# A change to a kernel

A Trainium2 kernel in raw Bass. Each change is traced through the code before it is run; then its result is given, and at the end why.

## The inputs

From the reference program:

~~~python
kernel_name = 'mk_vit_tower_d1_tok_img1024_r4_8304e5'
~~~

The reference program's inputs, by name, type and shape:

~~~text
x: float32 [32, 3, 128, 128]
L0_tok_W: float32 [768, 256]
L0_attn_W_qkv: float32 [256, 3072]
L0_attn_W_out: float32 [1024, 256]
L0_ffn_ln1_g: float32 [256]
L0_ffn_ln1_b: float32 [256]
L0_ffn_ln2_g: float32 [256]
L0_ffn_ln2_b: float32 [256]
L0_ffn_wq: float32 [256, 256]
L0_ffn_bq: float32 [256]
L0_ffn_wk: float32 [256, 256]
L0_ffn_bk: float32 [256]
L0_ffn_wv: float32 [256, 256]
L0_ffn_bv: float32 [256]
L0_ffn_wo: float32 [256, 256]
L0_ffn_bo: float32 [256]
L0_ffn_gate_w: float32 [256, 8]
L0_ffn_gate_b: float32 [8]
L0_ffn_w1: float32 [8, 256, 1024]
L0_ffn_b1: float32 [8, 1024]
L0_ffn_w2: float32 [8, 1024, 256]
L0_ffn_b2: float32 [8, 256]
~~~

## The kernel

This version passes the check below. Parts that the changes do not touch are left out, as marked.

~~~python
from contextlib import ExitStack
import concourse.bass as bass
from concourse import mybir
from concourse.alu_op_type import AluOpType as ALU
F32 = mybir.dt.float32
I32 = mybir.dt.int32
U32 = mybir.dt.uint32
ACT = mybir.ActivationFunctionType
AX_X = mybir.AxisListType.X
P = 128
IMAGES, CHANNELS, IMG, PATCH = 32, 3, 128, 16
GRID = IMG // PATCH
TOKENS = GRID * GRID
HID = 256
KH = HID // P
FEATURES = CHANNELS * PATCH * PATCH
FT = FEATURES // P
GROUP = 4
GROUPS = IMAGES // GROUP
GT = GROUP * TOKENS
FOLD = FEATURES // TOKENS
BANDS = GROUP * CHANNELS * GRID
FEATURE_LOADS = 16 * 2 * GROUP * CHANNELS
TILES = IMAGES * TOKENS // P
HEADS, D1, D2 = 16, 64, 16
PAIRS = HEADS // 2
HD = HEADS * D1
KO = HD // P
EXPERTS, FFN = 8, 1024
KF = FFN // P
# ... lines 31 to 33 left out
NOBODY = 2 * IMAGES * TOKENS
COLUMNS = {"ln1_g": 0, "ln1_b": 2, "ln2_g": 4, "ln2_b": 6, "bq": 8, "bk": 10, "bv": 12, "b1": 14}
ROWS = 14 + EXPERTS * KF
class Part:
    PHASES = {"start": "n", "first": "cn", "body": "cfn", "final": "cf", "last": "f"}
    def __init__(self, kind, i=None):
        self.kind = kind
        self.i = i
        phases = self.PHASES[kind]
        at = {"start": -1, "first": 0, "body": None if i is None else i + 1, "final": GROUPS - 1, "last": GROUPS}[kind]
        self.c = at if "c" in phases else None
        self.f = at - 1 if "f" in phases else None
        self.n = at + 1 if "n" in phases else None
class Ring:
    def __init__(self, nc, ctx, name, uses):
# ... lines 49 to 51 left out
        self.uses = {kind: [u for u in uses if u[1] in phases] for kind, phases in Part.PHASES.items()}
# ... lines 53 to 58 left out
    def _before(self, part, b, which):
        start, first, body, final = (self._count(kind, b)[which] for kind in ("start", "first", "body", "final"))
        return {
# ... lines 62 to 65 left out
            "last": start + first + (GROUPS - 2) * body + final,
# ... lines 67 to 70 left out
    def bank(self, part, step):
        return self.banks[self._where(part.kind, step) % 2]
# ... lines 73 to 76 left out
    def wait_full(self, engine, part, step):
        engine.wait_ge(self.full[self._where(part.kind, step) % 2], self._at(part, step, 0, 1))
    def wait_read(self, engine, part, step):
        engine.wait_ge(self.emptied[self._where(part.kind, step) % 2], self._at(part, step, 1, 1))
    def wait_read_in_previous(self, engine, part, step):
        tails = set()
        for kind in {"body": ("first", "body"), "final": ("body",), "last": ("final",)}[part.kind]:
            n = self._where(kind, step)
            tails.add((n % 2, self._count(kind, n % 2)[1] - self._count(kind, n % 2, n + 1)[1]))
# ... lines 86 to 89 left out
    def emptied_of(self, part, step):
        return self.emptied[self._where(part.kind, step) % 2]
def vit_tower(nc, x, tok_w, qkv_w, out_w, ln1_g, ln1_b, ln2_g, ln2_b, wq, bq, wk, bk, wv, bv, wo, bo,
              gate_w, gate_b, w1, b1, w2, b2, out):
    ctx = ExitStack()
    with ctx:
        def sb(name, shape, dt=F32, where=ctx):
            return where.enter_context(nc.sbuf_tensor(name, shape, dt))
        def sem(name):
            return ctx.enter_context(nc.semaphore(name))
        slot_rows = nc.dram_tensor("slot_rows", [SLOT_TILES * P, KEPT], F32, kind="Internal").ap()
        kept_all = sb("kept_all", [P, TILES, KEPT])
        logits_all = sb("logits_all", [P, TILES, EXPERTS])
        bo_row = sb("bo_row", [P, HID])
        gate_b_row = sb("gate_b_row", [P, EXPERTS])
        columns = sb("columns", [P, ROWS])
# ... lines 106 to 112 stand in the diff
        wait_carrier_pool = sb("wait_carrier_pool", [P, 4])
        iota_expert = sb("iota_expert", [P, EXPERTS])
        iota_tile = sb("iota_tile", [P, SLOT_TILES])
        iota_128 = sb("iota_128", [P, TILES])
        slot_of = sb("slot_of", [P, TILES], U32)
        expert_of = sb("expert_of", [P, SLOT_TILES], I32)
        def column(name, k, rows=slice(0, P)):
            return columns[rows, COLUMNS[name] + k:COLUMNS[name] + k + 1]
        tower = ExitStack()
        images_here = ExitStack()
        image_rows = sb("image_rows", [BANDS, PATCH, IMG], where=images_here)
        patch_rows = sb("patch_rows", [BANDS, GRID, PATCH, PATCH], where=images_here)
        images_here.close()
# ... lines 126 to 132 stand in the diff
        v_w = sb("v_w", [P, KH, HD], where=tower)
        out_w_sb = sb("out_w_sb", [P, KO, HID], where=tower)
# ... lines 135 to 154 stand in the diff
        u_bo = sb("u_bo", [P, 2, HID], where=tower)
        z1 = sb("z1", [P, 2, HID], where=tower)
        z2 = z1
        hnT = sb("hnT", [P, KH, GT], where=tower)
        hn2T = hnT
        fq = sb("fq", [P, KH, GT], where=tower)
        fkT = sb("fkT", [P, KH, GT], where=tower)
        fv_heads = sb("fv_heads", [P, 2, HEADS, 2 * D2], where=tower)
        fprobsT = sb("fprobsT", [P, HEADS, P], where=tower)
        vectors_here = ExitStack()
        vector_rows = sb("vector_rows", [ROWS, P], where=vectors_here)
        vectors_here.close()
        foT = sb("foT", [P, 2, KH, P], where=tower)
        x2 = sb("x2", [P, 2, HID], where=tower)
        small = {}
        for n in ("a", "u", "1", "2"):
            small[n] = (sb(f"stats_{n}", [P, 2, 6], where=tower), sb(f"moments_{n}", [P, 2, 2], where=tower),
                        sb(f"var_eps_{n}", [P, 2], where=tower), sb(f"rstd_{n}", [P, 2], where=tower))
        soft = {}
        for n in ("c", "f"):
            soft[n] = tuple(sb(f"{what}_{n}", [P, GROUP, PAIRS], where=tower) for what in ("max", "sum", "rsum"))
        tower.close()
        experts = ExitStack()
        expert_w = sb("expert_w", [P, EXPERTS, KH * FFN + KF * HID], where=experts)
# ... lines 179 to 202 left out
        turn = Ring(nc, ctx, "turn", [
# ... lines 204 to 206 left out
        proj = Ring(nc, ctx, "proj", [
            ("qk0", "c", 1), ("qk1", "c", 1), ("qk2", "c", 1), ("qk3", "c", 1), ("fqk0", "f", 1), ("fqk1", "f", 1),
            ("fv0", "f", 1), ("fv1", "f", 1), ("qk4", "c", 1), ("qk5", "c", 1), ("qk6", "c", 1), ("qk7", "c", 1), ("v00", "c", 1),
            ("v01", "c", 1), ("v10", "c", 1), ("v11", "c", 1), ("wo0", "f", 1), ("wo1", "f", 1), ("out0", "c", 1),
            ("gate0", "f", 1), ("gate1", "f", 1), ("tok0", "n", 1), ("tok1", "n", 1), ("out1", "c", 1)])
        score = Ring(nc, ctx, "score", [("fs0", "f", 1), ("fs1", "f", 1), ("fs2", "f", 1), ("fs3", "f", 1),
# ... lines 213 to 215 left out
        consts_made = sem("consts_made")
# ... lines 217 to 222 left out
        qkv_sorted = sem("qkv_sorted")
# ... lines 224 to 227 left out
        blocks_zero = sem("blocks_zero")
# ... lines 229 to 237 left out
        fq_heads_ready = sem("fq_heads_ready")
        softmax = {n: {s: sem(f"softmax_{n}_{s}") for s in ("max", "exp", "sum", "rsum", "probs")}
                   for n in ("c", "f")}
        residual_kept = sem("residual_kept")
# ... lines 242 to 264 left out
        expert_w1 = expert_w[:, :, 0:KH * FFN].rearrange("p e (k f) -> p e k f", k=KH)
        expert_w2 = expert_w[:, :, KH * FFN:].rearrange("p e (c h) -> p e c h", c=KF)
        by_token = features[:, 1:1 + GROUP * FEATURES].rearrange("p (n a) -> p n a", a=FOLD)
        def patches_of(n, half):
            at = n * PATCH * PATCH + 1 - half
            return (features[half * TOKENS:(half + 1) * TOKENS, at:at + PATCH * PATCH],
# ... lines 271 to 276 stand in the diff
            return per_group(FEATURE_LOADS, group, FEATURE_LOADS - FEATURE_LOADS // GROUP)
        block = ctx.enter_context(nc.Block())
        @block.sync
        def _(sync):
            def load_images(g):
                src = x[bass.ds(g * GROUP, GROUP)].rearrange("b c (i r) w -> (b c i) r w", i=GRID)
                sync.dma_start(image_rows[:], src).then_inc(image_landed, 16)
            def load_features(g, channels):
                sync.wait_ge(patch_rows_ready, g + 1)
                for n in channels:
                    for half in range(2):
                        sync.dma_start(*patches_of(n, half)).then_inc(features_landed, 16)
# ... lines 289 to 292 left out
            load_features(0, range((GROUP - 1) * CHANNELS))
            sync.dma_start(out_w_sb[:], out_w.rearrange("(c p) h -> p c h", p=P)).then_inc(out_w_landed, 16)
            def next_group(g):
                sync.wait_ge(image_used, g)
                load_images(g)
                load_features(g, range(GROUP * CHANNELS))
            next_group(1)
            sync.wait_ge(empty_row_made, 2)
            sync.dma_start(slot_rows.rearrange("(s p) h -> p s h", p=P),
                           empty_row[:].unsqueeze(1).broadcast_to([P, SLOT_TILES, KEPT])).then_inc(slots_cleared, 16)
            with sync.Fori(2, GROUPS) as g:
                next_group(g)
            def load_expert(e):
                sync.dma_start(expert_w1[:, e], w1[e].rearrange("(k p) f -> p k f", p=P))\
                    .then_inc(expert_landed[e], 16)
# ... lines 308 to 315 stand in the diff
            def load_slot_tile(s, buffer):
                sync.dma_start(slot_in[:, buffer], slot_rows[bass.ds(s * P, P), :]).then_inc(slot_in_landed[buffer], 16)
            def next_slot_tile(s, buffer):
                sync.wait_ge(slot_inT_full, s + 1)
                sync.wait_ge(slot_based, s + 1)
# ... lines 321 to 325 left out
            load_expert(EXPERTS - 1)
            with sync.Fori(0, (SLOT_TILES - 3) // 2) as pair:
                next_slot_tile(2 * pair, 0)
                next_slot_tile(2 * pair + 1, 1)
            next_slot_tile(SLOT_TILES - 3, 0)
        @block.gpsimd
# ... lines 332 to 338 stand in the diff
            pool.iota(iota_expert[:], pattern=[[1, EXPERTS]], base=0, channel_multiplier=0,
                      allow_small_or_imprecise_dtypes=True)
            pool.iota(iota_tile[:], pattern=[[1, SLOT_TILES]], base=0, channel_multiplier=0,
                      allow_small_or_imprecise_dtypes=True)
            pool.iota(iota_128[:], pattern=[[P, TILES]], base=0, channel_multiplier=0,
                      allow_small_or_imprecise_dtypes=True).then_inc(consts_made, 1)
            pool.wait_ge(consts_made, 1)
            pool.affine_select(out=identity[:], in_=identity[:], compare_op=ALU.not_equal, fill=1.0, base=0,
# ... lines 347 to 357 stand in the diff
            pool.memset(empty_row[:, 2 * HID:], float(NOBODY)).then_inc(empty_row_made, 1)
            pool.memset(fprobsT[:], 0.0)
            pool.memset(fv_heads[:], 0.0).then_inc(fv_heads_zero, 1)
            pool.wait_ge(patch_rows_ready, 1)
            for n in range((GROUP - 1) * CHANNELS, GROUP * CHANNELS):
                for half in range(2):
                    pool.dma_start(*patches_of(n, half)).then_inc(last_image_landed, 16)
            pool.wait_ge(qkv_landed, 32)
# ... lines 366 to 372 stand in the diff
                pool.wait_ge(norm[n]["moments"], per_group(2, group, 2))
                pool.tensor_tensor(var_eps[:], moments[:, :, 1], eps[:], ALU.add).then_inc(norm[n]["var_eps"], 1)
                pool.wait_ge(norm[n]["var_eps"], per_group(1, group, 1))
                pool.tensor_tensor(rstd[:], var_eps[:], minus_half[:], ALU.pow).then_inc(norm[n]["rstd"], 1)
            def scale_probs(n, tile, b, group):
                pool.wait_ge(softmax[n]["rsum"], per_group(GROUP, group, b + 1))
                rows = of_image(tile, b)
                pool.tensor_tensor(rows, rows, soft[n][2][:, b].unsqueeze(2).broadcast_to([P, PAIRS, TOKENS]),
                                   ALU.mult).then_inc(softmax[n]["probs"], 1)
            def bo_to_u(part):
                pool.wait_ge(norm["u"]["out"], per_group(2, part.f, 2))
                for j in range(2):
                    pool.tensor_tensor(u_bo[:, j], u[:, j], bo_row[:], ALU.add).then_inc(u_bo_ready, 1)
            def queries_by_head(part, images):
# ... lines 387 to 400 stand in the diff
                    pool.tensor_tensor(kept_all[:, bass.ds(part.f * 2 + j, 1), HID:2 * HID], h2[:, j:j + 1], x2[:, j:j + 1],
                                       ALU.add)\
                        .then_inc(residual_kept, 1)
            def keep_normed(part):
                for j in range(2):
                    pool.wait_ge(norm["2"]["out"], per_group(2, part.f, j + 1))
                    pool.tensor_copy(kept_all[:, bass.ds(part.f * 2 + j, 1), 0:HID], z2[:, j:j + 1]).then_inc(normed_kept, 1)
            def work(part):
# ... lines 409 to 419 left out
                if c is not None:
                    for b in range(GROUP):
# ... lines 422 to 428 left out
            work(Part("start"))
            for name, src in (("ln1_g", ln1_g), ("ln1_b", ln1_b), ("ln2_g", ln2_g), ("ln2_b", ln2_b),
                              ("bq", bq), ("bk", bk), ("bv", bv)):
                pool.dma_start(vector_rows[COLUMNS[name]:COLUMNS[name] + KH],
                               src.rearrange("(k p) -> k p", p=P)).then_inc(vectors_landed, 16)
# ... lines 434 to 437 left out
            for tile, src in ((wq_sb, wq), (wk_sb, wk), (wv_sb, wv), (wo_sb, wo), (gate_w_sb, gate_w)):
                pool.dma_start(tile[:], src.rearrange("(k p) h -> p k h", p=P)).then_inc(small_w_landed, 16)
            pool.wait_ge(rows_landed, 32)
            work(Part("first"))
            pool.wait_ge(slots_cleared, 16)
            with pool.Fori(0, GROUPS - 2) as i:
                work(Part("body", i))
            work(Part("final"))
            work(Part("last"))
# ... lines 447 to 457 left out
            def base(s, buffer, pair):
                e = pool.value_load(expert_of[0:1, bass.ds(s, 1)], min_val=0, max_val=EXPERTS - 1)
                pool.wait_ge(slot_in_landed[buffer], (pair + 1) * 16)
                pool.tensor_tensor(slot_base[:, buffer], slot_in[:, buffer, HID:2 * HID], b2_rows[:, bass.ds(e * HID, HID)],
                                   ALU.add)
                pool.tensor_copy(slot_token[:, buffer:buffer + 1], slot_in[:, buffer, 2 * HID:]).then_inc(slot_based, 1)
            def store(s, buffer):
                pool.wait_ge(slot_based, s + 1)
                pool.wait_ge(slot_out_ready, s + 1)
                pool.tensor_tensor(wait_carrier_pool[:, buffer:buffer + 1], eps[:, 0:1], eps[:, 0:1], ALU.add)
                pool.indirect_dma_start(out=out_rows,
                                        out_offset=bass.IndirectOffsetOnAxis(ap=slot_token[:, buffer:buffer + 1], axis=0),
                                        in_=slot_out[:], in_offset=None, bounds_check=IMAGES * TOKENS - 1,
                                        oob_is_err=False).then_inc(slot_out_stored, 16)
            pool.wait_ge(b2_landed, 16)
            base(0, 0, 0)
            pool.wait_ge(expert_landed[EXPERTS - 1], 32)
            pool.sem_inc(experts_resident, 1)
            base(1, 1, 0)
            store(0, 0)
            def slot_tile(s, buffer, pair):
                pool.wait_ge(slot_out_stored, 16 * s)
                pool.tensor_tensor(wait_carrier_pool[:, 2 + buffer:3 + buffer], eps[:, 0:1], eps[:, 0:1], ALU.add)
                base(s + 1, 1 - buffer, pair + 1)
# ... lines 482 to 489 left out
        def _(dve):
# ... lines 491 to 497 left out
            def normed(n, dst, src, group):
                dve.wait_ge(norm[n]["rstd"], per_group(1, group, 1))
                for j in range(2):
                    dve.tensor_scalar(dst[:, j], src[:, j], small[n][1][:, j, 0:1], small[n][3][:, j:j + 1],
                                      ALU.subtract, ALU.mult).then_inc(norm[n]["out"], 1)
            def minus_max(n, tile, b, part, step, group):
                score.wait_full(dve, part, step)
                scores = score.bank(part, step)[:].rearrange("p (h t) -> p h t", h=PAIRS)
                dve.tensor_reduce(soft[n][0][:, b], scores, AX_X, ALU.max).then_inc(softmax[n]["max"], 1)
                dve.wait_ge(softmax[n]["max"], per_group(GROUP, group, b + 1))
                dve.tensor_tensor(of_image(tile, b), scores,
                                  soft[n][0][:, b].unsqueeze(2).broadcast_to([P, PAIRS, TOKENS]), ALU.subtract)\
                    .then_inc(score.emptied_of(part, step), 1)
            def row_sums(n, tile, b, group):
                dve.wait_ge(softmax[n]["exp"], per_group(GROUP, group, b + 1))
                dve.tensor_reduce(soft[n][1][:, b], of_image(tile, b), AX_X, ALU.add)\
                    .then_inc(softmax[n]["sum"], 1)
                dve.wait_ge(softmax[n]["sum"], per_group(GROUP, group, b + 1))
                dve.reciprocal(soft[n][2][:, b], soft[n][1][:, b]).then_inc(softmax[n]["rsum"], 1)
            def from_ring(ring, part, step, dst, src):
                ring.wait_full(dve, part, step)
                dve.tensor_copy(dst, src(ring.bank(part, step))).then_inc(ring.emptied_of(part, step), 1)
# ... lines 520 to 527 stand in the diff
                dve.tensor_copy(patch_rows[:], image_rows[:].rearrange("p r (j w) -> p j r w", j=GRID))\
                    .then_inc(patch_rows_ready, 1)
            def qk_out(part, m):
# ... lines 531 to 540 stand in the diff
                dve.tensor_tensor(h2[:, j], proj.bank(part, f"out{j}")[:, 0:HID], h2[:, j], ALU.add)\
                    .then_inc(proj.emptied_of(part, f"out{j}"), 1)
            def work(part):
                c, f, n = part.c, part.f, part.n
                if f is not None:
                    proj.wait_read_in_previous(dve, part, "out1")
# ... lines 547 to 562 left out
                if f is not None:
                    proj.wait_full(dve, part, "fqk1")
                    bank = proj.bank(part, "fqk1")
                    dve.tensor_scalar(fq[:, 1], bank[:, 0:GT], column("bq", 1), None, ALU.add)
                    dve.tensor_scalar(fkT[:, 1], bank[:, GT:2 * GT], column("bk", 1), None, ALU.add)\
                        .then_inc(proj.emptied_of(part, "fqk1"), 1)
# ... lines 569 to 580 left out
                if f is not None:
                    odd_image_blocks(part, ("fpT00", "fpT01"), fprobsT)
                    minus_max("f", fprobs, 2, part, "fs2", f)
                    minus_max("f", fprobs, 3, part, "fs3", f)
# ... lines 585 to 602 left out
                if f is not None:
                    mix.wait_full(dve, part, "fo1")
                    for k in range(KH):
                        ins = dve.tensor_scalar(foT[:, 1, k], mix.bank(part, "fo1")[:, k * P:(k + 1) * P], column("bv", k),
                                                None, ALU.add)
                    ins.then_inc(mix.emptied_of(part, "fo1"), 1)
# ... lines 609 to 611 left out
                if f is not None:
                    for j in range(2):
                        dve.wait_ge(u_bo_ready, per_group(2, f, j + 1))
                        proj.wait_full(dve, part, f"wo{j}")
                        dve.tensor_tensor(x2[:, j], proj.bank(part, f"wo{j}")[:, 0:HID], u_bo[:, j], ALU.add)\
                            .then_inc(proj.emptied_of(part, f"wo{j}"), 1)
# ... lines 618 to 629 left out
                if f is not None:
                    for j in range(2):
                        proj.wait_full(dve, part, f"gate{j}")
                        dve.tensor_tensor(logits_all[:, bass.ds(f * 2 + j, 1)],
                                          proj.bank(part, f"gate{j}")[:, 0:EXPERTS].unsqueeze(1),
                                          gate_b_row[:].unsqueeze(1), ALU.add)\
                            .then_inc(proj.emptied_of(part, f"gate{j}"), 1)
# ... lines 637 to 644 left out
                    normed("a", z, h1, n)
                if c is not None:
                    h2_out(part, 1)
            by_patch(0)
            dve.wait_ge(qkv_landed, 32)
            by_kind = qkv_raw[:].rearrange("p k (m c s) -> p k s m c", m=PAIRS, s=3)
# ... lines 651 to 660 stand in the diff
            dve.wait_ge(rows_landed, 32)
            dve.wait_ge(columns_ready, 1)
            with dve.Fori(0, GROUPS - 2) as i:
                work(Part("body", i))
            work(Part("final"))
            work(Part("last"))
# ... lines 667 to 671 left out
            last = Part("last")
            for j in range(2):
                proj.wait_read(dve, last, f"gate{j}")
            dve.wait_ge(normed_kept, TILES)
            by_tile = [P, TILES, EXPERTS]
            ranks_of = iota_expert[:].unsqueeze(1).broadcast_to(by_tile)
            then(dve.tensor_reduce(r_max[:], logits_all[:], AX_X, ALU.max))
            then(dve.tensor_tensor(r_cand[:], logits_all[:], r_max[:].unsqueeze(2).broadcast_to(by_tile), ALU.is_lt))
            then(dve.scalar_tensor_tensor(r_cand[:], r_cand[:], float(EXPERTS), ranks_of, ALU.mult, ALU.add))
            then(dve.tensor_reduce(r_first[:], r_cand[:], AX_X, ALU.min))
            dve.tensor_tensor(chosen[:].rearrange("p e t -> p t e"), r_first[:].unsqueeze(2).broadcast_to(by_tile),
                              ranks_of, ALU.is_equal).then_inc(chosen_ready, 1)
            dve.wait_ge(ranks_ready, 2)
            ranks = score.banks[0][:, 0:EXPERTS * TILES].rearrange("p (e t) -> p e t", e=EXPERTS)
            totals = score.banks[1][:, 0:EXPERTS * TILES]
            totals_3d = totals.rearrange("p (e t) -> p e t", e=EXPERTS)
            flat = lambda tile: tile[:].rearrange("p e t -> p (e t)")
            then(dve.tensor_tensor_scan(flat(r_incl), ones[:], totals, 0.0, ALU.mult, ALU.add))
            then(dve.tensor_tensor(r_excl[:], r_incl[:], totals_3d, ALU.subtract))
            then(dve.tensor_reduce(r_count[:], totals_3d, AX_X, ALU.add))
            by_expert = [P, EXPERTS, TILES]
            then(dve.tensor_tensor(r_work[:], r_count[:].unsqueeze(2).broadcast_to(by_expert),
                                   iota_128[:].unsqueeze(1).broadcast_to(by_expert), ALU.is_gt))
            then(dve.tensor_reduce(r_tiles[:], r_work[:], AX_X, ALU.add))
            then(dve.tensor_tensor_scan(r_end[:], ones[:, 0:EXPERTS], r_tiles[:], 0.0, ALU.mult, ALU.add))
            then(dve.tensor_tensor(r_shift[:], r_end[:], r_tiles[:], ALU.subtract))
            then(dve.scalar_tensor_tensor(r_shift[:], r_shift[:], float(P), r_excl[:, :, 0], ALU.mult, ALU.subtract))
            then(dve.tensor_tensor(r_work[:], ranks, r_excl[:], ALU.add))
            then(dve.tensor_tensor(r_work[:], r_work[:], r_shift[:].unsqueeze(2).broadcast_to(by_expert), ALU.add))
            then(dve.tensor_tensor(r_work[:], r_work[:], chosen[:], ALU.mult))
            then(dve.tensor_reduce(r_slot[:], r_work[:].rearrange("p e t -> p t e"), AX_X, ALU.add))
            dve.tensor_copy(slot_of[:], r_slot[:]).then_inc(slots_ready, 1)
            by_slot = [P, SLOT_TILES, EXPERTS - 1]
            then(dve.tensor_tensor(r_ended[:], iota_tile[:].unsqueeze(2).broadcast_to(by_slot),
                                   r_end[:, 0:EXPERTS - 1].unsqueeze(1).broadcast_to(by_slot), ALU.is_ge))
            then(dve.tensor_reduce(r_expert[:], r_ended[:], AX_X, ALU.add))
# ... lines 708 to 711 left out
            def rows_in(s):
                turn_bank = turn.banks[0]
                dve.wait_ge(slot_inT_full, s + 1)
                for k in range(KH):
                    ins = dve.tensor_scalar(slot_inT[:, k], turn_bank[:, k * P:(k + 1) * P], column("ln2_g", k),
                                            column("ln2_b", k), ALU.mult, ALU.add)
# ... lines 718 to 723 left out
            def midT_half(s):
                dve.wait_ge(midT_full[1], s + 1)
                dve.wait_ge(b1_ready, s + 1)
                for n in range(KF // 2):
                    c = KF // 2 + n
                    ins = dve.tensor_scalar(midT[:, c], score.banks[1][:, n * P:(n + 1) * P], b1_now[:, c:c + 1], 0.0,
                                            ALU.add, ALU.max)
                ins.then_inc(midT_ready[1], 1)
            def rows_out(s, buffer, first=False):
# ... lines 733 to 736 left out
                dve.tensor_tensor(slot_out[:], mix.banks[0][:, 0:HID], slot_base[:, buffer], ALU.add)\
# ... lines 738 to 759 left out
        def _(act):
            def from_ring(ring, part, step, dst, src):
                ring.wait_full(act, part, step)
                act.activation(dst, src(ring.bank(part, step)), ACT.Copy).then_inc(ring.emptied_of(part, step), 1)
            def exps(n, tile, b, part, step, scale):
                score.wait_read(act, part, step)
                act.activation(of_image(tile, b), of_image(tile, b), ACT.Exp, scale=scale).then_inc(softmax[n]["exp"], 1)
# ... lines 767 to 784 stand in the diff
                    for j in range(2):
                        from_ring(turn, part, f"zT{j}", zT[:, :, j * P:(j + 1) * P],
                                  lambda bank: bank[:, 0:HID].rearrange("p (k t) -> p k t", k=KH))
                    qk_out(part, 0)
                    qk_out(part, 2)
                if f is not None:
                    turn.wait_full(act, part, "hnT")
                    for k in range(KH):
                        ins = act.activation(hnT[:, k], turn.bank(part, "hnT")[:, k * GT:(k + 1) * GT], ACT.Identity,
                                             scale=column("ln1_g", k), bias=column("ln1_b", k))
                    ins.then_inc(turn.emptied_of(part, "hnT"), 1)
                    proj.wait_full(act, part, "fqk0")
                    bank = proj.bank(part, "fqk0")
                    act.activation(fq[:, 0], bank[:, 0:GT], ACT.Identity, bias=column("bq", 0))
                    act.activation(fkT[:, 0], bank[:, GT:2 * GT], ACT.Identity, bias=column("bk", 0))\
                        .then_inc(proj.emptied_of(part, "fqk0"), 1)
                    for j in range(2):
                        proj.wait_full(act, part, f"fv{j}")
                        by_pair = proj.bank(part, f"fv{j}")[:, 0:HID].rearrange("p (g s d) -> p g s d", s=2, d=D2)
                        pairs = fv_heads[:, j].rearrange("p (g s) (r d) -> p g s r d", s=2, d=D2)
                        for side in range(2):
                            ins = act.activation(pairs[:, :, side, side], by_pair[:, :, side], ACT.Copy)
                        ins.then_inc(proj.emptied_of(part, f"fv{j}"), 1)
                if c is not None:
                    qk_out(part, 4)
                if f is not None:
                    exps("f", fprobs, 0, part, "fs0", D2 ** -0.5)
                if c is not None:
                    qk_out(part, 6)
                if f is not None:
                    exps("f", fprobs, 1, part, "fs1", D2 ** -0.5)
                if c is not None:
                    from_ring(proj, part, "v00", v_sb[:, 0, 0:512], lambda bank: bank[:])
                if f is not None:
                    even_image_blocks(part, ("fpT00", "fpT01"), fprobsT)
                    exps("f", fprobs, 2, part, "fs2", D2 ** -0.5)
                    exps("f", fprobs, 3, part, "fs3", D2 ** -0.5)
                if c is not None:
                    exps("c", probs, 0, part, "s0", D1 ** -0.5)
                    exps("c", probs, 1, part, "s1", D1 ** -0.5)
                if f is not None:
# ... lines 826 to 829 left out
                    ins.then_inc(mix.emptied_of(part, "fo0"), 1)
# ... lines 831 to 834 left out
                if c is not None:
                    exps("c", probs, 2, part, "s2", D1 ** -0.5)
                    exps("c", probs, 3, part, "s3", D1 ** -0.5)
# ... lines 838 to 841 left out
                if f is not None:
                    turn.wait_full(act, part, "z2T")
                    for k in range(KH):
                        ins = act.activation(hn2T[:, k], turn.bank(part, "z2T")[:, k * GT:(k + 1) * GT], ACT.Identity,
                                             scale=column("ln2_g", k), bias=column("ln2_b", k))
                    ins.then_inc(turn.emptied_of(part, "z2T"), 1)
                if c is not None:
                    if f is not None:
                        act.wait_ge(residual_kept, per_group(2, f, 2))
                    act.activation(h2[:], h1[:], ACT.Copy).then_inc(h1_moved, 1)
                    from_ring(mix, part, "o10", oT[:, 1, 0:KO // 2], lambda bank: bank[:].rearrange("p (a t) -> p a t", t=P))
                if n is not None:
                    if c is not None:
                        act.wait_ge(h1_moved, per_group(1, c, 1))
                    from_ring(proj, part, "tok0", h1[:, 0], lambda bank: bank[:, 0:HID])
            act.wait_ge(qkv_landed, 32)
            by_kind = qkv_raw[:].rearrange("p k (m c s) -> p k s m c", m=PAIRS, s=3)
# ... lines 859 to 865 stand in the diff
            with act.Fori(0, GROUPS - 2) as i:
                work(Part("body", i))
            work(Part("final"))
            work(Part("last"))
            def mid_half(s):
                act.wait_ge(mid_full[0], s + 1)
                act.activation(mid[:, 0:512], proj.banks[0][:], ACT.Copy).then_inc(mid_ready[0], 1)
            def midT_half(s):
                act.wait_ge(midT_full[0], s + 1)
                act.wait_ge(b1_ready, s + 1)
                for c in range(KF // 2):
                    ins = act.activation(midT[:, c], score.banks[0][:, c * P:(c + 1) * P], ACT.Relu, bias=b1_now[:, c:c + 1])
# ... lines 878 to 881 left out
                mid_half(s + 1)
            midT_half(SLOT_TILES - 1)
        @block.tensor
        def _(pe):
            def group_of(out_ap, pairs):
# ... lines 887 to 892 stand in the diff
                pe.wait_ge(features_landed, features_of(part.n))
                for j in range(2):
                    proj.wait_empty(pe, part, f"tok{j}")
                    group_of(proj.bank(part, f"tok{j}")[:, 0:HID],
                             [(by_token[:, j * P:(j + 1) * P, 2 * t], tok_w_sb[:, t]) for t in range(FT)])\
                        .then_inc(proj.full_of(part, f"tok{j}"), 1)
            def turn_rows(part, step, rows, ready, count):
                turn.wait_empty(pe, part, step)
                for j in range(2):
                    pe.wait_ge(ready, per_group(2, count, j + 1))
                    for k in range(KH):
                        ins = pe.transpose(turn.bank(part, step)[:, k * GT + j * P:k * GT + (j + 1) * P],
                                           rows[:, j, k * P:(k + 1) * P], identity[:])
                ins.then_inc(turn.full_of(part, step), 1)
            def turn_z(part):
                for j in range(2):
                    pe.wait_ge(norm["a"]["out"], per_group(2, part.c, j + 1))
                    turn.wait_empty(pe, part, f"zT{j}")
                    for k in range(KH):
                        ins = pe.transpose(turn.bank(part, f"zT{j}")[:, k * P:(k + 1) * P], z[:, j, k * P:(k + 1) * P],
                                           identity[:])
                        if (j, k) == (0, 0):
                            ins.then_inc(image_used, 1)
                    ins.then_inc(turn.full_of(part, f"zT{j}"), 1)
            def qk(part, m):
                step = f"qk{m}"
                if m == 0:
                    for j in range(2):
                        turn.wait_read(pe, part, f"zT{j}")
                proj.wait_empty(pe, part, step)
                for s in range(2):
                    ins = group_of(proj.bank(part, step)[:, s * GT:(s + 1) * GT],
                                   [(qk_w[:, k, m, s], zT[:, k]) for k in range(KH)])
                ins.then_inc(proj.full_of(part, step), 1)
            def values(part, j):
                for half in range(2):
                    step = f"v{j}{half}"
                    proj.wait_empty(pe, part, step)
                    for k in range(KH):
                        ins = pe.matmul(proj.bank(part, step)[:], zT[:, k, j * P:(j + 1) * P],
                                        v_w[:, k, half * 512:(half + 1) * 512], start=(k == 0), stop=(k == KH - 1))
                    ins.then_inc(proj.full_of(part, step), 1)
            def scores(part, b):
                if b == 0:
                    proj.wait_read(pe, part, "qk6")
# ... lines 938 to 957 stand in the diff
                for g in range(2):
                    step = f"{'f' if n == 'f' else ''}pT{j}{g}"
                    turn.wait_empty(pe, part, step)
                    for q in range(4):
                        m = 4 * g + q
                        ins = pe.transpose(turn.bank(part, step)[:, q * P:(q + 1) * P],
                                           tile[:, j, m].rearrange("p b t -> p (b t)"), identity[:])
                    ins.then_inc(turn.full_of(part, step), 1)
            def mix_values(part, j):
                for g in range(2):
                    turn.wait_read(pe, part, f"pT{j}{g}")
                    proj.wait_read(pe, part, f"v{j}{g}")
                for g in range(2):
                    step = f"o{j}{g}"
                    mix.wait_empty(pe, part, step)
                    for n in range(8):
                        h = 8 * g + n
                        rows = slice(h % 2 * D1, (h % 2 + 1) * D1)
                        ins = pe.matmul(mix.bank(part, step)[rows, n // 2 * P:(n // 2 + 1) * P],
                                        v_sb[:, j, h * D1:(h + 1) * D1], probsT[:, h], start=True, stop=True)
                    ins.then_inc(mix.full_of(part, step), 1)
            def fmix_values(part, j):
                for g in range(2):
                    turn.wait_read(pe, part, f"fpT{j}{g}")
# ... lines 982 to 984 left out
                for h in range(HEADS):
                    k, at = divmod(h * D2, P)
                    at -= at % (2 * D2)
                    ins = pe.matmul(mix.bank(part, step)[at:at + 2 * D2, k * P:(k + 1) * P], fv_heads[:, j, h],
# ... lines 989 to 1001 left out
            def fqkv(part):
                turn.wait_read(pe, part, "hnT")
                for m in range(KH):
                    proj.wait_empty(pe, part, f"fqk{m}")
                    for s, weights in enumerate((wq_sb, wk_sb)):
                        ins = group_of(proj.bank(part, f"fqk{m}")[:, s * GT:(s + 1) * GT],
                                       [(weights[:, k, m * P:(m + 1) * P], hnT[:, k]) for k in range(KH)])
                    ins.then_inc(proj.full_of(part, f"fqk{m}"), 1)
                for j in range(2):
                    proj.wait_empty(pe, part, f"fv{j}")
                    group_of(proj.bank(part, f"fv{j}")[:, 0:HID],
                             [(hnT[:, k, j * P:(j + 1) * P], wv_sb[:, k]) for k in range(KH)])\
                        .then_inc(proj.full_of(part, f"fv{j}"), 1)
            def gate(part):
                turn.wait_read(pe, part, "z2T")
# ... lines 1017 to 1021 left out
            def work(part):
# ... lines 1023 to 1081 left out
                    turn_rows(part, "z2T", z2, norm["2"]["out"], f)
                if c is not None:
                    mix_values(part, 1)
                if f is not None:
                    gate(part)
                if n is not None:
# ... lines 1088 to 1094 stand in the diff
            first = Part("first")
            work(first)
            for g in range(2):
                turn.wait_read(pe, first, f"pT1{g}")
            pe.wait_ge(vectors_landed, 128)
            pe.transpose(turn.banks[0][:, 0:ROWS], vector_rows[:], identity[0:ROWS, 0:ROWS]).then_inc(columns_turned, 1)
            pe.wait_ge(columns_ready, 1)
            pe.wait_ge(small_w_landed, 80)
            with pe.Fori(0, GROUPS - 2) as i:
                work(Part("body", i))
            work(Part("final"))
            work(Part("last"))
            pe.wait_ge(chosen_ready, 1)
            flat = chosen[:].rearrange("p e t -> p (e t)")
            pe.matmul(score.banks[0][:, 0:EXPERTS * TILES], earlier[:], flat, start=True, stop=True).then_inc(ranks_ready, 1)
            pe.matmul(score.banks[1][:, 0:EXPERTS * TILES], ones[:], flat, start=True, stop=True).then_inc(ranks_ready, 1)
# ... lines 1111 to 1113 left out
            def turn_in(s, buffer, pair):
                pe.wait_ge(slot_in_landed[buffer], (pair + 1) * 16)
                for k in range(KH):
                    ins = pe.transpose(turn.banks[0][:, k * P:(k + 1) * P], slot_in[:, buffer, k * P:(k + 1) * P],
                                       identity[:])
                ins.then_inc(slot_inT_full, 1)
            def up(s, e):
                pe.wait_ge(experts_resident, e + 1)
                pe.wait_ge(slot_inT_ready, s + 1)
                for half in range(2):
                    group_of(proj.banks[half][:],
                             [(slot_inT[:, k], expert_w[:, bass.ds(e, 1), k * FFN + half * 512:k * FFN + (half + 1) * 512])
                              for k in range(KH)]).then_inc(mid_full[half], 1)
            def turn_mid(s):
                for half in range(2):
                    pe.wait_ge(mid_ready[half], s + 1)
                    for n in range(KF // 2):
                        at = (half * KF // 2 + n) * P
                        ins = pe.transpose(score.banks[half][:, n * P:(n + 1) * P], mid[:, at:at + P], identity[:])
                    ins.then_inc(midT_full[half], 1)
            def down(s, e):
                for half in range(2):
                    pe.wait_ge(midT_ready[half], s + 1)
# ... lines 1137 to 1159 left out
def kernel(**inputs):
# ... lines 1161 to 1169 left out
    args.append(nc.dram_tensor("tower_out", (IMAGES, TOKENS, HID), F32, kind="ExternalOutput").ap())
# ... lines 1171 to 1173 left out
~~~

## The check

Each version is built for the chip and then run in the instruction-level simulator with its race detector on. The run must end, and the outputs must be finite and agree with the reference within bounds. A version can fail by a data race, a semaphore race, a deadlock, NaN or inf, wrong values, a read of memory that it has not written, or a refusal by the build. The simulator fills memory that was never written with NaN and refuses most reads of bytes that still belong to an earlier tile.

## Change 1, to the kernel above

~~~diff
--- before.py
+++ after.py
@@ -106,7 +106,8 @@
         identity = sb("identity", [P, P])
         earlier = sb("earlier", [P, P])
         ones = sb("ones", [P, P])
-        head_mask = sb("head_mask", [P, HEADS // KH])
+        head_of = sb("head_of", [P, HEADS // KH])
+        head_mask = sb("head_mask", [P, HEADS // KH // 2])
         minus_half = sb("minus_half", [P, 2])
         eps = sb("eps", [P, 2])
         wait_carrier = sb("wait_carrier", [P, 1])
@@ -126,7 +127,6 @@
         oT = sb("oT", [P, 2, KO, P], where=tower)
         probs = sb("probs", [P, 2, PAIRS, 2, TOKENS], where=tower)
         features = sb("features", [P, GROUP * FEATURES + 2], where=tower)
-        kT = sb("kT", [P, PAIRS, GT], where=tower)
         v_sb = sb("v_sb", [P, 2, HD], where=tower)
         tok_w_sb = sb("tok_w_sb", [P, FT, HID], where=tower)
         qk_w = sb("qk_w", [P, KH, PAIRS, 2, P], where=tower)
@@ -135,20 +135,20 @@
         raw_here = ExitStack()
         qkv_raw = sb("qkv_raw", [P, KH, 3 * HD], where=raw_here)
         raw_here.close()
-        q_diag = sb("q_diag", [P, PAIRS, GROUP, P], where=tower)
+        qkT = sb("qkT", [P, PAIRS, 2, GT], where=tower)
         probsT = sb("probsT", [P, HEADS, P], where=tower)
         h1 = sb("h1", [P, 2, HID], where=tower)
         z = sb("z", [P, 2, HID], where=tower)
         zT = sb("zT", [P, KH, GT], where=tower)
+        wq_sb = sb("wq_sb", [P, KH, HID], where=tower)
+        wk_sb = sb("wk_sb", [P, KH, HID], where=tower)
+        wv_sb = sb("wv_sb", [P, KH, HID], where=tower)
         h2 = sb("h2", [P, 2, HID], where=tower)
         fprobs = sb("fprobs", [P, 2, PAIRS, 2, TOKENS], where=tower)
         empty_here = ExitStack()
         empty_row = sb("empty_row", [P, KEPT], where=empty_here)
         empty_here.close()
-        fq_heads = sb("fq_heads", [P, 2, KH, HEADS // KH, TOKENS], where=tower)
-        wq_sb = sb("wq_sb", [P, KH, HID], where=tower)
-        wk_sb = sb("wk_sb", [P, KH, HID], where=tower)
-        wv_sb = sb("wv_sb", [P, KH, HID], where=tower)
+        fq_heads = sb("fq_heads", [P, GROUP, KH, HEADS // KH // 2, TOKENS], where=tower)
         wo_sb = sb("wo_sb", [P, KH, HID], where=tower)
         gate_w_sb = sb("gate_w_sb", [P, KH, EXPERTS], where=tower)
         u = sb("u", [P, 2, HID], where=tower)
@@ -271,6 +271,9 @@
                     patch_rows[n * GRID:(n + 1) * GRID].rearrange("p j r w -> p j (r w)"))
         def of_image(tile, b):
             return tile[:, b // 2, :, b % 2]
+        def heads_of(tile, step):
+            order = "p (g s m) t -> p g m s t" if step.startswith("f") else "p (g m s) t -> p g m s t"
+            return tile[:].rearrange(order, g=2, m=4)
         def per_group(per, group, done):
             return group * per + done
         def features_of(group):
@@ -308,8 +311,10 @@
                 sync.dma_start(expert_w2[:, e], w2[e].rearrange("(c p) h -> p c h", p=P))\
                     .then_inc(expert_landed[e], 16)
             proj.wait_read(sync, Part("final"), "out1")
-            for e in range(EXPERTS - 1):
+            for e in range(EXPERTS - 2):
                 load_expert(e)
+            proj.wait_read(sync, Part("last"), "fv1")
+            load_expert(EXPERTS - 2)
             for j in range(2):
                 proj.wait_read(sync, Part("last"), f"gate{j}")
             sync.wait_ge(normed_kept, TILES)
@@ -332,7 +337,7 @@
         def _(pool):
             pool.memset(identity[:], 0.0)
             pool.memset(earlier[:], 1.0)
-            pool.memset(head_mask[:], 1.0)
+            pool.memset(head_of[:], 1.0)
             pool.memset(minus_half[:], -0.5)
             pool.memset(eps[:], EPS)
             pool.memset(ones[:], 1.0)
@@ -347,11 +352,14 @@
                                pattern=[[-1, P]], channel_multiplier=1)
             pool.affine_select(out=earlier[:], in_=earlier[:], compare_op=ALU.is_gt, fill=0.0, base=0,
                                pattern=[[1, P]], channel_multiplier=-1)
-            pool.affine_select(out=head_mask[:], in_=head_mask[:], compare_op=ALU.is_ge, fill=0.0, base=0,
+            pool.affine_select(out=head_of[:], in_=head_of[:], compare_op=ALU.is_ge, fill=0.0, base=0,
                                pattern=[[-D2, HEADS // KH]], channel_multiplier=1).then_inc(consts_made, 1)
             pool.wait_ge(consts_made, 2)
-            pool.affine_select(out=head_mask[:], in_=head_mask[:], compare_op=ALU.is_ge, fill=0.0, base=D2 - 1,
+            pool.affine_select(out=head_of[:], in_=head_of[:], compare_op=ALU.is_ge, fill=0.0, base=D2 - 1,
                                pattern=[[D2, HEADS // KH]], channel_multiplier=-1).then_inc(consts_made, 1)
+            pool.wait_ge(consts_made, 3)
+            pool.tensor_tensor(head_mask[:], head_of[:, 0:HEADS // KH // 2], head_of[:, HEADS // KH // 2:], ALU.add)\
+                .then_inc(consts_made, 1)
             pool.iota(kept_all[:, :, 2 * HID], pattern=[[P, TILES]], base=0, channel_multiplier=1,
                       allow_small_or_imprecise_dtypes=True)
             pool.memset(empty_row[:, 0:2 * HID], 0.0).then_inc(empty_row_made, 1)
@@ -366,7 +374,6 @@
             by_kind = qkv_raw[:].rearrange("p k (m c s) -> p k s m c", m=PAIRS, s=3)
             pool.tensor_copy(v_w[:, 1].rearrange("p (m c) -> p m c", m=PAIRS), by_kind[:, 1, 2]).then_inc(qkv_sorted, 1)
             pool.wait_ge(qkv_sorted, 3)
-            pool.memset(q_diag[:, PAIRS // 2:], 0.0)
             pool.memset(probsT[:], 0.0).then_inc(blocks_zero, 1)
             def root(n, group):
                 _, moments, var_eps, rstd = small[n]
@@ -387,14 +394,12 @@
                 for m in range(KH):
                     proj.wait_read(pool, part, f"fqk{m}")
                 for b in images:
-                    if b >= 2:
-                        score.wait_full(pool, part, f"fs{b - 2}")
                     for m in range(KH):
-                        pool.tensor_tensor(
-                            fq_heads[:, b % 2, m],
-                            fq[:, m, b * TOKENS:(b + 1) * TOKENS].unsqueeze(1).broadcast_to([P, HEADS // KH, TOKENS]),
-                            head_mask[:].unsqueeze(2).broadcast_to([P, HEADS // KH, TOKENS]),
-                            ALU.mult).then_inc(fq_heads_ready, 1)
+                        by_head = [P, HEADS // KH // 2, TOKENS]
+                        pool.tensor_tensor(fq_heads[:, b, m],
+                                           fq[:, m, b * TOKENS:(b + 1) * TOKENS].unsqueeze(1).broadcast_to(by_head),
+                                           head_mask[:].unsqueeze(2).broadcast_to(by_head),
+                                           ALU.mult).then_inc(fq_heads_ready, 1)
             def keep_residual(part):
                 for j in range(2):
                     proj.wait_read(pool, part, f"wo{j}")
@@ -520,8 +525,8 @@
             def odd_image_blocks(part, steps, dst):
                 for g, step in enumerate(steps):
                     turn.wait_full(dve, part, step)
-                    src = turn.bank(part, step)[TOKENS:P].rearrange("p (h t) -> p h t", h=8)
-                    dve.tensor_copy(dst[TOKENS:P, 8 * g:8 * g + 8, TOKENS:P], src)\
+                    dve.tensor_copy(heads_of(dst, step)[TOKENS:P, g, :, :, TOKENS:P],
+                                    turn.bank(part, step)[TOKENS:P].rearrange("p (m s t) -> p m s t", m=4, s=2))\
                         .then_inc(turn.emptied_of(part, step), 1)
             def by_patch(g):
                 dve.wait_ge(image_landed, 16 * (g + 1))
@@ -531,10 +536,7 @@
                 step = f"qk{m}"
                 proj.wait_full(dve, part, step)
                 bank = proj.bank(part, step)
-                for half in range(2):
-                    rows = slice(half * D1, (half + 1) * D1)
-                    dve.tensor_copy(q_diag[rows, m, :, rows], bank[rows, 0:GT].rearrange("p (b t) -> p b t", b=GROUP))
-                dve.tensor_copy(kT[:, m], bank[:, GT:2 * GT]).then_inc(proj.emptied_of(part, step), 1)
+                dve.tensor_copy(qkT[:, m].rearrange("p s t -> p (s t)"), bank[:]).then_inc(proj.emptied_of(part, step), 1)
             def h2_out(part, j):
                 proj.wait_full(dve, part, f"out{j}")
                 dve.wait_ge(h1_moved, per_group(1, part.c, 1))
@@ -651,10 +653,8 @@
             for s in range(2):
                 dve.tensor_copy(qk_w[:, 0, :, s], by_kind[:, 0, s])
             dve.tensor_copy(v_w[:, 0].rearrange("p (m c) -> p m c", m=PAIRS), by_kind[:, 0, 2]).then_inc(qkv_sorted, 1)
-            dve.wait_ge(qkv_sorted, 3)
-            dve.memset(q_diag[:, 0:PAIRS // 2], 0.0).then_inc(blocks_zero, 1)
             work(Part("start"))
-            dve.wait_ge(blocks_zero, 2)
+            dve.wait_ge(blocks_zero, 1)
             work(Part("first"))
             dve.wait_ge(columns_turned, 1)
             dve.tensor_copy(columns[:], turn.banks[0][:, 0:ROWS]).then_inc(columns_ready, 1)
@@ -767,18 +767,15 @@
             def even_image_blocks(part, steps, dst):
                 for g, step in enumerate(steps):
                     turn.wait_full(act, part, step)
-                    src = turn.bank(part, step)[0:TOKENS].rearrange("p (h t) -> p h t", h=8)
-                    act.activation(dst[0:TOKENS, 8 * g:8 * g + 8, 0:TOKENS], src, ACT.Copy)\
+                    act.activation(heads_of(dst, step)[0:TOKENS, g, :, :, 0:TOKENS],
+                                   turn.bank(part, step)[0:TOKENS].rearrange("p (m s t) -> p m s t", m=4, s=2), ACT.Copy)\
                         .then_inc(turn.emptied_of(part, step), 1)
             def qk_out(part, m):
                 step = f"qk{m}"
                 proj.wait_full(act, part, step)
                 bank = proj.bank(part, step)
-                for half in range(2):
-                    rows = slice(half * D1, (half + 1) * D1)
-                    act.activation(q_diag[rows, m, :, rows],
-                                   bank[rows, 0:GT].rearrange("p (b t) -> p b t", b=GROUP), ACT.Copy)
-                act.activation(kT[:, m], bank[:, GT:2 * GT], ACT.Copy).then_inc(proj.emptied_of(part, step), 1)
+                act.activation(qkT[:, m].rearrange("p s t -> p (s t)"), bank[:], ACT.Copy)\
+                    .then_inc(proj.emptied_of(part, step), 1)
             def work(part):
                 c, f, n = part.c, part.f, part.n
                 if c is not None:
@@ -859,7 +856,7 @@
             act.activation(qk_w[:, 1, :, 0], by_kind[:, 1, 0], ACT.Copy)
             act.activation(qk_w[:, 1, :, 1], by_kind[:, 1, 1], ACT.Copy).then_inc(qkv_sorted, 1)
             work(Part("start"))
-            act.wait_ge(blocks_zero, 2)
+            act.wait_ge(blocks_zero, 1)
             work(Part("first"))
             act.wait_ge(columns_ready, 1)
             act.wait_ge(fv_heads_zero, 1)
@@ -887,6 +884,8 @@
                 for n, (lhsT, rhs) in enumerate(pairs):
                     ins = pe.matmul(out_ap, lhsT, rhs, start=(n == 0), stop=(n == len(pairs) - 1))
                 return ins
+            def carry_wait(bank):
+                pe.matmul(bank[0:32, 0:2], identity[:, 0:32], identity[:, 0:2], start=True, stop=True)
             def tokens(part):
                 if part.kind == "start":
                     pe.wait_ge(last_image_landed, FEATURE_LOADS // GROUP)
@@ -938,20 +937,24 @@
                     proj.wait_read(pe, part, "qk7")
                 step = f"s{b}"
                 score.wait_empty(pe, part, step)
+                carry_wait(score.bank(part, step))
                 for m in range(PAIRS):
-                    ins = pe.matmul(score.bank(part, step)[:, m * TOKENS:(m + 1) * TOKENS], q_diag[:, m, b],
-                                    kT[:, m, b * TOKENS:(b + 1) * TOKENS], start=True, stop=True)
+                    for rows in (slice(0, D1), slice(D1, 2 * D1)):
+                        ins = pe.matmul(score.bank(part, step)[rows, m * TOKENS:(m + 1) * TOKENS],
+                                        qkT[rows, m, 0, b * TOKENS:(b + 1) * TOKENS],
+                                        qkT[rows, m, 1, b * TOKENS:(b + 1) * TOKENS], start=True, stop=True)
                 ins.then_inc(score.full_of(part, step), 1)
             def fscores(part, b):
                 pe.wait_ge(fq_heads_ready, per_group(GROUP * KH, part.f, KH * (b + 1)))
                 step = f"fs{b}"
                 score.wait_empty(pe, part, step)
+                carry_wait(score.bank(part, step))
                 for m in range(KH):
-                    for g in range(PAIRS // KH):
-                        at = (m * PAIRS // KH + g) * TOKENS
-                        ins = pe.matmul(score.bank(part, step)[:, at:at + TOKENS],
-                                        fq_heads[:, b % 2, m, 2 * g:2 * g + 2].rearrange("p h t -> p (h t)"),
-                                        fkT[:, m, b * TOKENS:(b + 1) * TOKENS], start=True, stop=True)
+                    for r in range(PAIRS // KH):
+                        at = (m * PAIRS // KH + r) * TOKENS
+                        for rows in (slice(0, P // 2), slice(P // 2, P)):
+                            ins = pe.matmul(score.bank(part, step)[rows, at:at + TOKENS], fq_heads[rows, b, m, r],
+                                            fkT[rows, m, b * TOKENS:(b + 1) * TOKENS], start=True, stop=True)
                 ins.then_inc(score.full_of(part, step), 1)
             def turn_probs(part, n, tile, j, group):
                 pe.wait_ge(softmax[n]["probs"], per_group(GROUP, group, 2 * j + 2))
@@ -1088,7 +1091,7 @@
                     tokens(part)
                 if c is not None:
                     out_proj(part, 1)
-            pe.wait_ge(consts_made, 3)
+            pe.wait_ge(consts_made, 4)
             pe.wait_ge(tok_w_landed, 16)
             work(Part("start"))
             pe.wait_ge(qkv_sorted, 3)
~~~

### Trace

1. The diff, hunk by hunk.
- Constants: `head_of` [P,8] is new and `head_mask` shrinks to [P,4].
- Tower tiles: `kT` goes, `q_diag` becomes `qkT` [P,8,2,256], `wq_sb`, `wk_sb`, `wv_sb` move in front of `h2`, and `fq_heads` becomes [P,4,2,4,64].
- Helper: `heads_of` reorders the head index.
- Sync: experts 0 to 5 load after `out1` of final, and expert 6 after `fv1` of last.
- Pool: the mask is built in four steps (`consts_made` reaches 4), the `q_diag` memset goes, and `queries_by_head` loses its `fs{b-2}` wait.
- DVE and ACT: odd and even blocks go through `heads_of`, `qk_out` is one copy, and `blocks_zero` waits become 1.
- PE: `carry_wait` is new, `scores` and `fscores` use 64-row halves, and the constant wait is 4.

2. Is the mask right? `head_of[p,h]` is 1 for 16h <= p < 16h+16. Adding columns 0:4 and 4:8 makes column r equal 1 on head r (partitions below 64) and head r+4 (64 and up). `pool.wait_ge(consts_made, 3)` follows the second select, and the add raises the count to 4. PE waits for 4. All three operands are fp32 in SBUF. This part holds.

3. Does each score land under its head? In `fscores`, m=1, r=2, rows 64:128 writes column block 6 with head 8+4+2=14. In the transpose, pair 6 is g=1, q=2, side 1. `"p (g s m) t -> p g m s t"` gives 8·1+4·1+2=14. For `scores`, pair 6 side 1 is head 13, and `(g m s)` gives 8+4+1=13. First pair: heads 0 and 4 for `f`, 0 and 1 for `c`. Source and destination are both [64,4,2,64], so the values agree.

4. Do the half matmuls conflict in PSUM? Rows 0:64 write partitions 0:64; rows 64:128 write 64:128. The row tiles differ, but so do the quadrants; the Trainium skill's PSUM page states its measured collision between row tiles per bank and quadrant. `carry_wait` writes partitions 0:32, columns 0:2, after `score.wait_empty`. The later matmuls, each with `start=True`, overwrite those columns. No open group loses a partial sum. Operand and output starts of 0 and 64 are legal tile positions.

5. Does dropping the `fs{b-2}` wait expose `fq_heads`? The tile now has four image slots, so images 0 to 3 do not share. For group f+1, slot b is rewritten only after `proj.wait_read(pool, part, f"fqk{m}")`. That needs PE's fqk matmuls of group f+1, which PE issues and completes after group f's `fscores`. The count per image is 2, and PE waits `KH * (b + 1)`: 2 for b=0, 8 for b=3. `fkT` is covered by the same fqk reads.

6. Is `qkT` safe over `qkv_raw`? `qkv_raw` is 24 KiB, covering `qkT` (16) and `probsT` (8). The first `qkT` write follows PE's qk matmul, which comes after `pe.wait_ge(qkv_sorted, 3)`. Pool clears `probsT` after its own wait for 3. `blocks_zero` now has one increment and waits of 1. The copy of `bank[:]` reads 512 columns, and two 256-column groups write them all. No stale read appears.

7. Do the early expert loads still miss live tower tiles? `expert_w` is the first tile after `tower.close()`, so it starts where `oT` starts. One expert is 2048+2048 floats, 16384 bytes. In bytes from `oT`, alignment padding left out, the ends in the new version are: `oT` 8192, `probs` 16384, `features` 28680 (3074 floats), `v_sb` 36872, `tok_w_sb` 43016, `qk_w` 59400, `v_w` 67592, `out_w_sb` 75784, `qkT` 92168, `probsT` 100360, `h1` 102408, `z` 104456, `zT` 106504, `wq_sb` 108552, `wk_sb` 110600, `wv_sb` 112648, `h2` 114696.

8. Experts 0 to 5 cover 0 to 98304, ending inside `probsT`. Those tiles belong to work finished before `out1` of final: `qkT` for scores, `probsT` for mixing, `oT` and `out_w_sb` for the output projection. That batch is clear.

9. Expert 6 covers 98304 to 114688. It takes the end of `probsT`, `h1`, `z`, `zT`, the three weights and, padding left out, `h2` from 112648 on, all but its last 8 bytes. The wait on `fv1` covers the weights: `fqkv` reads `wv_sb` last for `fv1`. Does it cover `h2`? In the earlier layout `kT` added 8192 and the three weights were absent, so `h2` started, padding left out, at 114696, 8 bytes above expert 6's end. The move lowers it by 2048.

10. Who reads `h2` in part last? Pool's `keep_residual` does, with f = 7: `proj.wait_read(pool, part, f"wo{j}")`, then `kept_all[...] = h2[:, j:j + 1] + x2[:, j:j + 1]`. `x2` is itself made from `wo{j}` after the attention: scores, softmax, `fmix_values`, then the output projection. `fv1` feeds that chain through `fv_heads`, so `fv1` being emptied comes before `wo0`. ACT's own wait, `act.wait_ge(residual_kept, per_group(2, f, 2))` before it rewrites `h2`, shows that `h2` lives until that point.

11. Does something else hold the DMA back? Sync does `proj.wait_read(sync, Part("last"), "fv1")` and goes straight to `load_expert(EXPERTS - 2)`. Its `w2` transfer writes `expert_w[:, 6, 2048:]`, bytes 106496 to 114688, over both halves of `h2`. The `gate{j}` and `normed_kept` waits come only before expert 7. So the write to `h2` and Pool's read have no order between them. Alignment padding would move `h2` up by some tens of bytes at most, not by 2040.

12. Remaining places. `empty_row` still aliases the start of `fq_heads`, and `pool.wait_ge(slots_cleared, 16)` stands before the body loop that first writes it. `wq_sb` at 106504 is beyond `qkv_raw`, which ends at 100360. The smaller footprint makes space no issue. The new sync wait on `fv1` depends only on ACT emptying it, which does not wait for expert 6, so no cycle forms.

13. Weighing: the head order, mask and PSUM use hold. The certain fault is expert 6's `w2` load into `h2` while the last group's residual add is still to read it. On any schedule the two are unordered; a race detector should report this before the wrong residual rows reach the output comparison. The forecast is a data race.

Verdict before the run: it fails with a data race (chance of passing: 4 in 100).

### Result

The version failed with a data race.

~~~text
RaceCondition: Single-core race (core 0)
READ(h2) without proper synchronization with prior op WRITE(expert_w) that updates expert_landed6 to 32, but this READ only waited on expert_landed6 >= 0. The prior op is SDMA packets on HWDGE queue of SP (qSPDynamicHW) engines 0,1,2,3,4,5,6,7,8,9,10,11,12,13,14,15 (#212 on engine 0).
Prior Instruction I-162 :  SP DMACopy out=[dt.float32@expert_w_set+26624:[[32768, 128], [256, 8], [1, 256]]] in=[dt.float32@in_L0_ffn_w2_set+1572864:[[256, 128], [32768, 8], [1, 256]]] queue=qSPDynamicHW mode=Copy oob_is_err=True cce_op=AluOpType.bypass single_packet=False ant_dge_precooked=True  update:S[expert_landed6]+=16
Current Instruction I-493 :  PL TensorTensor wait:S[proj0_emptied]>=95 out=[dt.float32@kept_all_set+7438:[[8208, 128], [1, 256]]] in=[dt.float32@h2_set:[[512, 128], [1, 256]], dt.float32@x2_set:[[512, 128], [1, 256]]] op=AluOpType.add  update:S[residual_kept]++1
~~~

## Trying a fix

Steps 9 to 11 found it: I-162 is expert 6's `w2` load, I-493 Pool's `h2` read in `keep_residual`. The `fv1` wait precedes that read, so the load must also wait for `residual_kept` to reach 16; expert 7 comes later in Sync order, covering `h2`'s last bytes.

~~~diff
--- before.py
+++ after.py
@@ -315,4 +315,5 @@
                 load_expert(e)
             proj.wait_read(sync, Part("last"), "fv1")
+            sync.wait_ge(residual_kept, per_group(2, GROUPS - 1, 2))
             load_expert(EXPERTS - 2)
             for j in range(2):
~~~

Eight groups with two increments each make 16, so the new wait follows both final reads of `h2`. Those reads do not depend on expert 6, so no cycle appears, and no tile moves. The remaining risk is a second fault: later tower tiles moved down under expert-phase tiles whose placement and loads are left out. That risk is moderate, since most printed users wait for `gate` and `normed_kept`. Chance of passing: 80 in 100.

The patched version passed the check.

The patched version passed, which confirms that ordering expert 6's load behind `residual_kept` at 16 removes the conflict on `h2`; it was not run on a chip. The patch cures the fault, and the layout and the new head order stay. It gives up expert 6's possible overlap with the last group's attention, also for the `w1` half, which ends at 106496, below `h2`. Raising `h2` by 2048 bytes would put it past expert 6 again.

## Why change 1 failed

Deciding rule, from the code and the message: a DMA into reused bytes must be ordered after the last use of what they held, here a read. Before the change the layout protected these lines: `h2` began past expert 6, at 114696 with padding left out. Removing `kT` (8192 bytes) and moving three weights (6144) before `h2` lost that margin, and the `fv1` wait did not replace it.

A chip could be harmed too (not run): the Trainium skill says engines are ordered only by semaphores, so expert weights can enter the residual.

The trace in hindsight. The forecast was right. Steps 9 to 11 decided it: 112648 for `h2`, padding left out, 114688 for the end of expert 6, and the gap between the `fv1` wait and the read behind `wo{j}`. Recounting the layout of step 7, padding left out, gives the same values. The message bears out step 11 on padding: the overlap is real. Step 8's claim that work under experts 0 to 5 has ended leans partly on `work` bodies left out; the message names only expert 6, and the patched version keeps those loads and passed. No second fault showed.

To carry over. When tiles are reordered under a buffer that is loaded early over them, recompute each tile's byte range against every early load, and check that the load is ordered after the last read or write of each tile it now covers.
